# A change to a kernel

A Trainium2 kernel in raw Bass. Each change is traced through the code before it is run; then its result is given, and at the end why.

## The kernel

This version passes the check below. Parts that the changes do not touch are left out, as marked.

~~~python
from contextlib import ExitStack
import numpy as np
import concourse.bass as bass
from concourse import mybir
F32 = mybir.dt.float32
BF16 = mybir.dt.bfloat16
ALU = mybir.AluOpType
ACT = mybir.ActivationFunctionType
AX = mybir.AxisListType
ds = bass.ds
P = 128
B, T, D = 2, 1024, 256
NT = B * T // P
TB = T // P
KC = D // P
GT = 4
NG = NT // GT
LN_EPS = 1e-5
# ... lines 19 to 42 left out
def hold(eng, sem, value, passed):
    eng.wait_ge(sem, value)
    if not isinstance(value, int):
        eng.sem_inc(passed, 1)
class Semaphores:
    def __init__(self, nc, ctx, prefix=""):
        self.nc, self.ctx, self.prefix, self.made = nc, ctx, prefix, []
    def __call__(self, name):
        self.made.append(self.ctx.enter_context(self.nc.semaphore(self.prefix + name)))
        return self.made[-1]
    def clear(self):
        with self.nc.Block() as block:
            @block.gpsimd
            def _(pool):
                for s in self.made:
                    pool.sem_clear(s)
class Count:
    def __init__(self, eng, sem):
        self.eng, self.sem, self.n, self.base = eng, sem, 0, 0
    def step(self, ins):
        ins.then_inc(self.sem, 1)
        self.n += 1
        return ins
    def join(self):
        self.eng.wait_ge(self.sem, self.base + self.n)
    def link(self, ins):
        self.step(ins)
        self.join()
def attention_inputs(nc, K, w_qkv_in, x_in, lam_in):
    X, ident, qk_parts, VA = K.X, K.ident, K.qk_parts, K.VA
    with ExitStack() as ctx:
        sb = lambda n, s, d=F32: ctx.enter_context(nc.sbuf_tensor(n, s, d))
        sem = Semaphores(nc, ctx)
        w = sb("a0_w", [P, KC, 3 * D])
        xn = sb("a0_xn", [P, GT, D])
        xT = sb("a0_xT", [P, KC, GT * P])
        stats = sb("a0_stats", [P, NT, 6])
        mv = sb("a0_mv", [P, NT, 2])
        rstd = sb("a0_rstd", [P, NT])
        mhalf = K.mhalf
# ... lines 83 to 86 left out
        turned = ctx.enter_context(nc.psum_tensor("a0_turned", [P, KC, GT * P], F32))
# ... lines 88 to 90 left out
        s_ident, s_rstd, s_pool, s_dve, s_act = (sem("a0_s_ident"), sem("a0_s_rstd"), sem("a0_s_pool"),
                                                 sem("a0_s_dve"), sem("a0_s_act"))
        s_stat = sem("a0_s_stat")
        s_xn, s_turned, s_xT, s_qk, s_v = sem("a0_s_xn"), sem("a0_s_turned"), sem("a0_s_xT"), sem("a0_s_qk"), sem("a0_s_v")
# ... lines 95 to 97 left out
        block = ctx.enter_context(nc.Block())
# ... lines 99 to 106 left out
            def in_order(g):
                hold(sp, s_lo, 4 * g + 4, K.s_held)
                sp.dma_start(qk_parts.rearrange("j s c t -> c (j s) t")[:, :, ds(g * GT * P, GT * P)],
                             parts[:].rearrange("p j s t -> p (j s) t")).then_inc(s_parts, 16)
                hold(sp, s_parts, 16 * g + 16, K.s_held)
# ... lines 112 to 136 left out
            def in_order(g):
                for j in range(4):
                    hold(pool, s_rest, 4 * g + j + 1, K.s_held)
                    pool.tensor_copy(parts[:, j, 1, :], rest[:, j, :]).then_inc(s_mid, 1)
# ... lines 141 to 147 left out
        def _(dve):
# ... lines 149 to 167 left out
            def normal(g):
                dve.wait_ge(s_turned, g)
                for k in range(GT):
                    dve.tensor_scalar(xn[:, k, :], X[:, ds(g * GT + k, 1), :], mv[:, ds(g * GT + k, 1), 0],
                                      rstd[:, ds(g * GT + k, 1)], ALU.subtract, ALU.mult).then_inc(s_xn, 1)
# ... lines 173 to 191 left out
        def _(act):
            act.wait_ge(s_lame, 1)
            act.activation(lam_s[:, 2:4], lam_s[:, 0:2], ACT.Exp).then_inc(s_lame, 1)
            def in_order(g):
                act.wait_ge(s_turned, g + 1)
                act.wait_ge(s_v, g)
                act.activation(xT[:], turned[:], ACT.Copy).then_inc(s_xT, 1)
                act.wait_ge(s_parts, 16 * g)
                for j in range(4):
                    act.wait_ge(s_qk, 4 * g + j + 1)
                    act.activation(parts[:, j, 0, :], qk_ps[:, j, :], ACT.Copy).then_inc(s_hi, 1)
            in_order(0)
            with act.Fori(1, NG) as g:
                in_order(g)
# ... lines 206 to 232 left out
def attention_heads(nc, K):
# ... lines 234 to 238 left out
    with ExitStack() as ctx:
        sb = lambda n, s, d=F32: ctx.enter_context(nc.sbuf_tensor("a1_" + n, s, d))
        ps = lambda n, s, d=F32: ctx.enter_context(nc.psum_tensor("a1_" + n, s, d))
        sem = Semaphores(nc, ctx, "a1_")
# ... lines 243 to 253 left out
        sq, ms, r = sb("sq", [P, NT, VD0]), sb("ms", [P, NT]), K.rms
        nat, sc, OT, misc = ps("nat", [P, 2, 512]), ps("sc", [P, 3, 512]), ps("OT", [P, T]), ps("misc", [P, 512])
        W, G = K.W_raw, 2 * NWG // H0
# ... lines 257 to 266 left out
        block = ctx.enter_context(nc.Block())
# ... lines 268 to 314 left out
        def _(pool):
# ... lines 316 to 319 left out
            def outputs(h):
# ... lines 321 to 334 left out
            def ternary(h):
# ... lines 336 to 339 left out
                link = lambda ins: (e.step(ins), hold(pool, s_tern, e.base + e.n, K.s_held))
# ... lines 341 to 357 left out
            def period(h):
                if h.next(1).exists():
                    values_of(h.next(1))
                for n in DIAG_CHUNKS:
# ... lines 362 to 364 left out
                    col, last = 0, None
                    for kt, q0, w in PROB_CHUNKS[n]:
                        if q0 == kt * P:
                            v = PT[:, n % 3, :, col:col + P]
                            last = pool.affine_select(out=v, in_=v, compare_op=ALU.is_ge, fill=0.0, base=0,
# ... lines 370 to 386 left out
        def _(dve):
            dve.memset(mpart[:], NEG).then_inc(s_mdve, 1)
            dve.wait_ge(s_mdve, 1)
            def unit_maxima(h, u):
# ... lines 391 to 395 left out
                src = nat[:, u % 2, 0:cnt * w].rearrange("p (a w) -> p a w", a=cnt)
# ... lines 397 to 401 left out
            def split(h):
# ... lines 403 to 416 left out
            def outputs(h):
                dve.wait_ge(s_ons, h.count(2, 2))
                dve.wait_ge(s_tn, h.count(1, 1))
                dve.reciprocal(rec[:], ONS[:, :, :, VD0]).then_inc(s_rec, 1)
                dve.wait_ge(s_rec, h.count(2, 1))
                dve.tensor_scalar(rec[:, :, 2:4], rec[:, :, 2:4], K.neglam[:, 0:1], None, ALU.mult).then_inc(s_rec, 1)
            def squares(h):
                dve.wait_ge(s_sq, h.count(1, 1))
                dve.tensor_reduce(ms[:], sq[:], AX.X, ALU.add).then_inc(s_sum, 1)
                dve.wait_ge(s_sum, h.count(1, 1))
                c = (1.0 - LAMBDA_INIT) ** -2
                dve.tensor_scalar(r[:, :, ds(h.n, 1)].rearrange("p t a -> p (t a)"), ms[:], c / VD0, c * LN_EPS, ALU.mult,
                                  ALU.add).then_inc(s_ms, 1)
            def period(h):
                first, second = h.next(1), h.next(2)
# ... lines 432 to 458 left out
        def _(act):
# ... lines 460 to 467 left out
            def period(h):
                last = h.next(-1)
# ... lines 470 to 489 left out
        def _(pe):
# ... lines 491 to 510 left out
            def maxima(h):
                first, second = h.next(1), h.next(2)
# ... lines 513 to 564 left out
            def period(h):
                last, between = h.next(-1), maxima(h)
# ... lines 567 to 587 left out
            last = Head(0, H0 - 1)
# ... lines 589 to 592 left out
def add_normalised(nc, ctx, K, name, semaphore):
    sb = lambda n, s, d=F32: ctx.enter_context(nc.sbuf_tensor(f"{name}_{n}", s, d))
    sem = lambda n: semaphore(f"{name}_{n}")
    stats, mv, rstd, ys = sb("stats", [P, GT, 6]), sb("mv", [P, GT, 2]), sb("rstd", [P, GT]), sb("ys", [P, GT, D])
    s_stat, s_mv, s_var, s_rstd, s_ys, s_add = (sem("s_stat"), sem("s_mv"), sem("s_var"), sem("s_rstd"), sem("s_ys"),
                                                sem("s_add"))
    class Tail:
        added = s_add
        scaled = s_ys
        def vector(self, dve, y_ps, g, between=None):
            for k in range(GT):
                dve.bn_stats(stats[:, k, :], y_ps[:, k, :]).then_inc(s_stat, 1)
            hold(dve, s_stat, GT * g + GT, K.s_held)
            for k in range(GT):
                dve.bn_aggr(mv[:, k, :], stats[:, k, :]).then_inc(s_mv, 1)
# ... lines 608 to 610 left out
            dve.wait_ge(s_add, g)
            for k in range(GT):
                dve.tensor_scalar(ys[:, k, :], y_ps[:, k, :], mv[:, k, 0:1], rstd[:, k:k + 1], ALU.subtract,
                                  ALU.mult).then_inc(s_ys, 1)
        def gpsimd(self, pool, g):
            hold(pool, s_mv, GT * g + GT, K.s_held)
            hold(pool, s_ys, GT * g, K.s_held)
            pool.tensor_scalar(rstd[:], mv[:, :, 1], LN_EPS, None, ALU.add).then_inc(s_var, 1)
            pool.wait_ge(s_var, g + 1)
            pool.tensor_tensor(rstd[:], rstd[:], K.mhalf[:, 0:GT], ALU.pow).then_inc(s_rstd, 1)
            pool.wait_ge(s_ys, GT * g + GT)
            x = K.X[:, ds(g * GT, GT), :]
            pool.tensor_tensor(x, x, ys[:], ALU.add).then_inc(s_add, 1)
    return Tail()
def attention_output(nc, K):
    DIFF = K.DIFF
    with ExitStack() as ctx:
        sb = lambda n, s, d=F32: ctx.enter_context(nc.sbuf_tensor(n, s, d))
        sem = Semaphores(nc, ctx)
        r = K.rms
        dn = sb("a2_dn", [P, GT, D])
        dT = sb("a2_dT", [P, KC, GT * P])
# ... lines 633 to 644 stand in the diff
            def scaled(g):
                dve.wait_ge(s_turned, g)
                for k in range(GT):
                    dve.tensor_tensor(dn[:, k, :].rearrange("p (h d) -> p h d", h=H0),
                                      DIFF[:, ds(g * GT + k, 1), :, :].rearrange("p t h d -> p (t h) d"),
                                      r[:, ds(g * GT + k, 1), :].rearrange("p t (h a) -> p (t h) a", a=1)
                                      .broadcast_to([P, H0, VD0]), ALU.mult).then_inc(s_dn, 1)
            def in_order(g, last=False):
                if not last:
                    scaled(g + 1)
                dve.wait_ge(s_y, g + 1)
                tail.vector(dve, y_ps, g)
            scaled(0)
            in_order(0)
            with dve.Fori(1, NG - 1) as g:
                in_order(g)
            in_order(NG - 1, last=True)
        @block.gpsimd
        def _(pool):
            def in_order(g):
                tail.gpsimd(pool, g)
            in_order(0)
            with pool.Fori(1, NG) as g:
# ... lines 668 to 680 stand in the diff
                pe.wait_ge(s_dn, GT * g + GT)
                pe.wait_ge(s_dT, g)
                for k in range(GT):
                    for m in range(KC):
                        ins = pe.transpose(turned[:, m, k * P:(k + 1) * P], dn[:, k, m * P:(m + 1) * P], K.ident[:])
                ins.then_inc(s_turned, 1)
            def in_order(g, last=False):
                pe.wait_ge(s_dT, g + 1)
                pe.wait_ge(tail.scaled, GT * g)
                for k in range(GT):
                    for m in range(KC):
                        ins = pe.matmul(y_ps[:, k, :], dT[:, m, k * P:(k + 1) * P], K.w_proj[:, m, :],
                                        start=(m == 0), stop=(m == KC - 1))
# ... lines 694 to 704 stand in the diff
    K.lam_in, K.neglam = sb("lam_in", [P, 4, HD0]), sb("neglam", [P, 1])
    K.QS, K.KS = sb("QS", [P, 3, 2, B * T], BF16), sb("KS", [P, 3, 2, B * T], BF16)
    K.rms = sb("rms", [P, NT, H0])
    K.W_raw = sb("W_raw", [P, 2 * NWG, WG])
    K.s_ffn = ctx.enter_context(nc.semaphore("s_ffn"))
    K.qk_parts = nc.dram_tensor("qk_parts", [4, 3, P, B * T], BF16, kind="Internal").ap()
TOPK = T // 8
S = B * TOPK
# ... lines 713 to 721 left out
def route(nc, K, w):
    HS, ET, SEL = K.HS, K.ET, K.SEL
    with ExitStack() as ctx:
        sb = lambda n, s, d=F32: ctx.enter_context(nc.sbuf_tensor(n, s, d))
        ps = lambda n, s, d=F32: ctx.enter_context(nc.psum_tensor(n, s, d))
        sem = Semaphores(nc, ctx)
        stats, mv, rstd = sb("b0_stats", [P, NT, 6]), sb("b0_mv", [P, NT, 2]), sb("b0_rstd", [P, NT])
# ... lines 729 to 735 left out
        before = sb("b0_before", [P, P])
# ... lines 737 to 744 left out
        (s_st, s_mv, s_rstd, s_hs, s_sc, s_spr, s_srow, s_hit, s_tot, s_sel, s_rank, s_rc, s_e, s_et, s_etc, s_g, s_gc, s_pool,
         s_cst) = (
            sem("b0_" + n) for n in "st mv rstd hs sc spr srow hit tot sel rank rc e et etc g gc pool cst".split())
        brow, s_brow, s_bt = sb("b0_brow", [H1 + KV1, 2, HD1]), sem("b0_brow_s"), sem("b0_bt")
        ctx.callback(sem.clear)
        block = ctx.enter_context(nc.Block())
        @block.sync
        def _(sp):
            load_routed(sp, K, w, ROUTED_LOADS[:1])
            hh = HD1 // 2
            for r0, n, src in ((0, H1, w["bq"]), (H1, KV1, w["bk"])):
                rows = src.rearrange("(h d) -> h d", d=HD1)
                sp.dma_start(brow[r0:r0 + n, 0, :], rows).then_inc(s_brow, 16)
                sp.dma_start(brow[r0:r0 + n, 1, 0:hh], rows[:, hh:HD1]).then_inc(s_brow, 16)
                sp.dma_start(brow[r0:r0 + n, 1, hh:HD1], rows[:, 0:hh]).then_inc(s_brow, 16)
            load_routed(sp, K, w, ROUTED_LOADS[1:])
# ... lines 761 to 835 left out
        def _(act):
            act.wait_ge(s_bt, 1)
            for k, dst in enumerate((K.b_qk, K.b_qk_sw)):
                act.activation(dst[:], r_ps[:, 128 * (k + 1):128 * (k + 1) + H1 + KV1], ACT.Copy).then_inc(s_bt, 1)
            for q in range(4):
                act.wait_ge(s_et, q + 1)
                act.activation(ET[:, 4 * q:4 * q + 4, :], et_ps[:, 4 * q:4 * q + 4, :], ACT.Copy).then_inc(s_etc, 1)
# ... lines 843 to 881 left out
def routed_ffn(nc, K):
    XS, ROPE = K.XS, K.ROPE
    NQ = H1 + KV1
    with ExitStack() as ctx:
        sb = lambda n, s, d=F32: ctx.enter_context(nc.sbuf_tensor(n, s, d))
        ps = lambda n, s, d=F32: ctx.enter_context(nc.psum_tensor(n, s, d))
        sem = Semaphores(nc, ctx)
        sq = sb("b1_sq", [P, B, D])
        rs = sb("b1_rs", [P, B])
        h = sb("b1_h", [P, B, D])
        hT = sb("b1_hT", [P, KC, S])
# ... lines 893 to 907 left out
        y_ps = ps("b1_y", [P, B, D])
# ... lines 909 to 912 left out
        block = ctx.enter_context(nc.Block())
# ... lines 914 to 949 left out
        def _(dve):
# ... lines 951 to 965 left out
            def outputs(g):
                dve.wait_ge(s_o, g + 1)
                dve.tensor_copy(aT[:, 2 * g:2 * g + 2, :].rearrange("p h s -> p (h s)"), o_ps[:]).then_inc(s_oc, 1)
# ... lines 969 to 1042 left out
        def _(pe):
            turn_h(pe, 0)
            pe.wait_ge(s_hT, 1)
            for u in range(NQ):
                if u in (0, H1):
                    pe.wait_ge(K.s_loaded["w_q" if u == 0 else "w_k"], 16)
                W = K.w_q if u < H1 else K.w_k
# ... lines 1050 to 1081 left out
            def turn(g):
                pe.wait_ge(s_pn, g + 1)
                if g >= 1:
                    pe.wait_ge(s_ptc, g)
                for e in range(2):
                    for n in range(3):
                        ins = pe.transpose(t_ps[:, e, n * P:(n + 1) * P], prob[:, g % 2, e, n * P:(n + 1) * P],
                                           K.ident[:])
                ins.then_inc(s_pt, 1)
# ... lines 1091 to 1137 left out
def routed_output(nc, K):
    with ExitStack() as ctx:
        sem = Semaphores(nc, ctx)
        y_ps = ctx.enter_context(nc.psum_tensor("b2_y", [P, 2, GT, D], F32))
        out = ctx.enter_context(nc.sbuf_tensor("b2_out", [P, GT, D], F32))
        s_y, s_o = sem("b2_y_"), sem("b2_o_")
        tail = add_normalised(nc, ctx, K, "b2t", sem)
        ctx.callback(sem.clear)
        block = ctx.enter_context(nc.Block())
        @block.tensor
        def _(pe):
            for g in range(NG):
                if g >= 2:
                    pe.wait_ge(s_o, GT * (g - 1))
                for k in range(GT):
                    t = g * GT + k
                    ins = pe.matmul(y_ps[:, g % 2, k, :], K.ET[:, t, :], K.GX[:, t // TB, :], start=True, stop=True)
                ins.then_inc(s_y, 1)
        @block.vector
        def _(dve):
            for g in range(NG):
                dve.wait_ge(s_y, g + 1)
                dve.wait_ge(tail.scaled, GT * g)
                for k in range(GT):
                    t = g * GT + k
                    dve.scalar_tensor_tensor(out=out[:, k, :], in0=K.HS[:, t, :], scalar=K.NSEL[:, t:t + 1],
                                             in1=y_ps[:, g % 2, k, :], op0=ALU.mult, op1=ALU.add).then_inc(s_o, 1)
                dve.wait_ge(s_o, GT * g + GT)
                tail.vector(dve, out, g)
        @block.gpsimd
        def _(pool):
            for g in range(NG):
                tail.gpsimd(pool, g)
# ... lines 1171 to 1180 left out
    sb = lambda n, s, d=F32: ctx.enter_context(nc.sbuf_tensor(n, s, d))
    K.w_q, K.w_k, K.w_v = sb("w_q", [P, KC, H1 * HD1]), sb("w_k", [P, KC, KV1 * HD1]), sb("w_v", [P, KC, KV1 * HD1])
    K.w_o = sb("w_o", [P, H1 * HD1 // P, D])
    K.w_gate, K.w_up, K.w_down = sb("w_gate", [P, KC, FF1]), sb("w_up", [P, KC, FF1]), sb("w_down", [P, FF1 // P, D])
    K.w_router, K.ln1, K.ln2, K.b_v = sb("w_router", [P, D]), sb("ln1", [P, D]), sb("ln2", [P, D]), sb("b_v", [P, KV1 * HD1])
    K.rope_tab = sb("rope_tab", [P, TB, 2 * HD1])
    K.routed = dict(w_router=K.w_router, ln1=K.ln1, rope_tab=K.rope_tab, w_q=K.w_q, w_k=K.w_k, b_v=K.b_v, w_v=K.w_v, w_o=K.w_o,
                    ln2=K.ln2, w_gate=K.w_gate, w_up=K.w_up, w_down=K.w_down)
    K.s_loaded = {n: ctx.enter_context(nc.semaphore("loaded_" + n)) for n in ROUTED_LOADS}
    K.b_qk, K.b_qk_sw = sb("b_qk", [P, H1 + KV1]), sb("b_qk_sw", [P, H1 + KV1])
    K.HS, K.ET = sb("HS", [P, NT, D]), sb("ET", [P, NT, P])
    K.SCORE, K.SEL, K.NSEL = sb("SCORE", [P, NT]), sb("SEL", [P, NT]), sb("NSEL", [P, NT])
    K.XS, K.GX, K.ROPE = sb("XS", [P, B, D + 1]), sb("GX", [P, B, D]), sb("ROPE", [P, 2, S])
STEPS, H2, HD2, NMEM, MD = 3, 8, 128, 256, 128
MC = NMEM // P
ROUNDS = 3
def memory_products(nc, K, w):
    with ExitStack() as ctx:
        sb = lambda n, s, d=F32: ctx.enter_context(nc.sbuf_tensor("c0_" + n, s, d))
        sem = Semaphores(nc, ctx, "c0_")
        mem, WkT, WvT, WoT, Wq = K.memory, K.WkT, K.WvT, K.WoT, K.Wq
        stats, mv, rstd, mn, mnT = (sb("stats", [P, MC, 6]), sb("mv", [P, MC, 2]), sb("rstd", [P, MC]),
# ... lines 1203 to 1210 left out
        s_st, s_pool, s_rs, s_mn, s_T, s_mT, s_kv, s_kvc, s_pr, s_prc, s_beta, s_trs, s_t = (
            sem(n) for n in "st pool rs mn T mT kv kvc pr prc beta trs t".split())
        ctx.callback(sem.clear)
        block = ctx.enter_context(nc.Block())
        @block.sync
        def _(sp):
            load_memory(sp, K, w)
# ... lines 1218 to 1296 left out
def memory_attention(nc, K):
    NR = ROUNDS
    UNITS = len(UNIT_TILES)
# ... lines 1300 to 1303 left out
    SCORE_BANKS, TURN_BANKS = 3, 2
    LAST = NR + 2
    tile_of, step_of, unit_at, before = UNIT_TILES, [], {}, []
# ... lines 1307 to 1312 left out
    outputs, output_end, k, n, p = {}, [], 0, 0, 0
# ... lines 1314 to 1330 left out
    with ExitStack() as ctx:
        sb = lambda n, s, d=F32: ctx.enter_context(nc.sbuf_tensor("c1_" + n, s, d))
        ps = lambda n, s: ctx.enter_context(nc.psum_tensor("c1_" + n, s, F32))
        sem = Semaphores(nc, ctx, "c1_")
        xs, hT, ys = sb("xs", [P, 2, D]), sb("hT", [P, 2, KC, P]), sb("ys", [P, 2, D])
# ... lines 1336 to 1341 left out
        ystat, ymv, yr, ynm = sb("ystat", [P, 2, 6]), sb("ymv", [P, 2, 2]), sb("yr", [P, 2]), sb("ynm", [P, 2])
        z_ps, T_ps, y_ps, h_ps = ps("z", [P, SCORE_BANKS, 512]), ps("T", [P, TURN_BANKS, 512]), ps("y", [P, 2, 512]), ps("h", [P, 512])
        s_ra, s_rp = [sem(f"ra{r}") for r in range(NR + 1)], [sem(f"rp{r}") for r in range(NR + 1)]
        (s_z, s_zc, s_max, s_first, s_tau0, s_stat, s_chain, s_tau, s_T, s_w, s_xs, s_hps, s_hT, s_y, s_yst, s_yp, s_yr, s_ys,
         s_add) = (sem(n) for n in "z zc max first tau0 stat chain tau T w xs hps hT y yst yp yr ys add".split())
        ctx.callback(sem.clear)
        block = ctx.enter_context(nc.Block())
        def split(i, h):
            return R[:, slot(i), h // 2, :].rearrange("p (n e) -> p n e", e=2)[:, :, h % 2]
# ... lines 1351 to 1361 left out
        def wait_slot(eng, i):
            if step_of[i] == 0 and slot_of[tile_of[i]][1] is not None:
                eng.wait_ge(s_y, finish.index(slot_of[tile_of[i]][1]) + 1)
# ... lines 1365 to 1367 left out
            else:
                eng.wait_ge(s_ra[r], by_act(i, r) + act_heads(i, r).index(h) + 1)
        @block.sync
# ... lines 1371 to 1377 stand in the diff
                tile, step = tile_of[i], step_of[i]
                if step == 0:
                    pe.wait_ge(s_hT, KC * (tile + 1))
                for b in banks:
# ... lines 1382 to 1386 left out
                    for e in range(2):
                        h = 2 * b + e
                        for m in range(2):
                            L, G = (hT[:, tile % 2, m, :], K.M) if step == 0 else (weights(i, h, m), K.G)
                            ins = pe.matmul(z_ps[:, n % SCORE_BANKS, e * NMEM:(e + 1) * NMEM], L, G[:, m, h, :], start=(m == 0), stop=(m == 1))
                    ins.then_inc(s_z, 1)
            def transposes(i, banks):
                for b in banks:
# ... lines 1395 to 1403 left out
                    ins.then_inc(s_T, 1)
            def products(some):
                for k, n in some:
                    i = unit_at[finish[k], STEPS - 1]
                    if n == 0:
                        pe.wait_ge(s_w, 4 * i + 4)
                        if k >= 2:
                            pe.wait_ge(s_ys, k - 1)
                    h, m = divmod(n, MC)
                    ins = pe.matmul(y_ps[:, k % 2, 0:D], weights(i, h, m), K.VO[:, m, h, :], start=(n == 0), stop=(n == 15))
                    if n == 15:
                        ins.then_inc(s_y, 1)
            def turn(tile):
                pe.wait_ge(s_xs, tile + 1)
                if tile >= 1:
                    pe.wait_ge(s_hT, KC * tile)
                for m in range(KC):
                    ins = pe.transpose(h_ps[:, m * P:(m + 1) * P], xs[:, tile % 2, m * P:(m + 1) * P], K.ident[:])
                ins.then_inc(s_hps, 1)
# ... lines 1423 to 1436 left out
        def _(act):
# ... lines 1438 to 1445 left out
            def squares(i):
                for b in range(4):
                    n = 4 * i + b
                    act.wait_ge(s_T, n + 1)
                    act.activation(R[:, slot(i), b, :], T_ps[:, n % TURN_BANKS, :], ACT.Square).then_inc(s_w, 1)
# ... lines 1451 to 1512 left out
        def _(dve):
# ... lines 1514 to 1560 left out
            def next_thresholds(p):
# ... lines 1562 to 1584 left out
                if p - LAST >= 0:
                    last = min(p - LAST, UNITS - 1)
# ... lines 1587 to 1591 left out
            for p in range(FIRST, END):
                first = first_threshold(p - 1) if exists(p - 1) else iter(())
                for r in range(NR):
# ... lines 1595 to 1597 left out
                    if r == 0 and p - 1 in output_end:
                        k = output_end.index(p - 1)
                        dve.wait_ge(s_y, k + 1)
                        dve.bn_stats(ystat[:, k % 2, :], y_ps[:, k % 2, 0:D]).then_inc(s_yst, 1)
                    if r == 1 and p - 1 in output_end:
                        k = output_end.index(p - 1)
                        dve.wait_ge(s_yst, 2 * k + 1)
                        if k >= 2:
                            dve.wait_ge(s_yr, k - 1)
                        dve.bn_aggr(ymv[:, k % 2, :], ystat[:, k % 2, :]).then_inc(s_yst, 1)
                    if r == 1 and p - 2 in output_end:
                        k = output_end.index(p - 2)
                        dve.wait_ge(s_ys, k + 1)
                        dve.tensor_tensor(K.X[:, finish[k], :], K.X[:, finish[k], :], ys[:, k % 2, :], ALU.add).then_inc(s_add, 1)
                    if r == 1 and p + 2 in begin:
# ... lines 1613 to 1615 left out
                        dve.tensor_scalar(xs[:, tile % 2, :], K.X[:, tile, :], K.x_mean[:, tile:tile + 1],
                                          K.x_rstd[:, tile:tile + 1], ALU.subtract, ALU.mult).then_inc(s_xs, 1)
# ... lines 1618 to 1620 left out
                if exists(p):
                    for n, _ in enumerate(largest(p)):
# ... lines 1623 to 1627 left out
UNIT_TILES = (0, 1, 2, 3, 4, 5, 0, 1, 2, 3, 6, 7, 5, 0, 2, 1, 6, 7, 3, 4, 5, 8, 6, 9, 10, 4, 11, 7, 12, 8, 9, 13, 14, 10, 11, 15, 12, 9,
              13, 14, 11, 15, 10, 8, 13, 12, 14, 15)
ROOT_SLOPE, ROOT_AT_0 = 0.5 * 8.0 ** -0.5, 0.5 * 8.0 ** 0.5
# ... lines 1631 to 1637 stand in the diff
def alloc_memory_inputs(nc, ctx, K):
    sb = lambda n, s, d=F32: ctx.enter_context(nc.sbuf_tensor(n, s, d))
    K.memory, K.WkT, K.WvT = sb("memory", [P, MC, MD]), sb("WkT", [P, H2 * HD2]), sb("WvT", [P, H2 * HD2])
    K.WoT, K.Wq = sb("WoT", [P, H2, D]), sb("Wq", [P, H2, D])
    K.g_mem, K.b_mem, K.beta = sb("g_mem", [P, 1]), sb("b_mem", [P, 1]), sb("beta", [P, H2])
    K.s_mem = ctx.enter_context(nc.semaphore("s_mem"))
def load_memory(sp, K, w):
    row = lambda a, n_: a.rearrange("(a n) -> a n", a=1).broadcast_to([P, n_])
    col = lambda a, m=0: a.rearrange("(p a) -> p a", a=1)[m * P:(m + 1) * P, :]
    K.MEM_LOADS = 0
    for dst, src in ((K.memory[:], w["memory"].rearrange("(c p) d -> p c d", p=P)), (K.g_mem[:], col(w["g_mem"])),
# ... lines 1649 to 1651 left out
                     *((dst[:, m:m + 1], col(w[n], m)) for dst, n in ((K.g_state, "g_state"), (K.b_state, "b_state"))
                       for m in range(KC))):
        sp.dma_start(dst, src).then_inc(K.s_mem, 16)
        K.MEM_LOADS += 1
FF3, WG = 1024, 64
HC = FF3 // P
NWG = D * FF3 // P // WG
# ... lines 1659 to 1860 stand in the diff
                     w[name].rearrange("(c p) n -> p c n", p=P)).then_inc(K.s_ffn, 16)
class Shared:
    pass
def sandwich(nc, w, out):
    K = Shared()
    with ExitStack() as ctx:
        sb = lambda n, s, d=F32: ctx.enter_context(nc.sbuf_tensor(n, s, d))
        K.X, K.ident, K.ident_bf, K.mask = (sb("X", [P, NT, D]), sb("ident", [P, P]), sb("ident_bf", [P, P], BF16),
                                            sb("mask", [P, P], BF16))
# ... lines 1870 to 1876 stand in the diff
            alloc_attention(nc, stage, K)
            K.w_proj_in = w["L0_attn_Wproj"]
            attention_inputs(nc, K, w["L0_attn_Wqkv"], w["L0_attn_x"], [w["L0_attn_lambda_" + n] for n in ("q1", "k1", "q2", "k2")])
            attention_heads(nc, K)
            attention_output(nc, K)
        with ExitStack() as stage:
            alloc_routed(nc, stage, K)
# ... lines 1884 to 1887 left out
        with ExitStack() as stage:
            alloc_memory(nc, stage, K)
            with ExitStack() as inputs:
                alloc_memory_inputs(nc, inputs, K)
# ... lines 1892 to 1899 stand in the diff
    from concourse.bass_utils import run_bass_kernel_spmd
    layouts = dict(inputs)
    for n in ("Wk", "Wv", "Wo"):
        layouts[f"L1_attn_{n}T"] = np.asarray(layouts.pop("L1_attn_" + n)).T
# ... lines 1904 to 1914 left out
~~~

## The check

Each version is built for the chip and then run in the instruction-level simulator with its race detector on. The run must end, and the outputs must be finite and agree with the reference within bounds. A version can fail by a data race, a semaphore race, a deadlock, NaN or inf, wrong values, a read of memory that it has not written, or a refusal by the build. The simulator fills memory that was never written with NaN and refuses most reads of bytes that still belong to an earlier tile. The race detector takes semaphore waits and drains, with what follows from them, as order. Queue order serves between TensorE's matmuls and transposes, except in the row-tile case below; on another engine it does not order a compute instruction's write after an earlier compute instruction's read, whatever the distance. It also counts as data races, when nothing orders them, two engines on one PSUM bank and 32-partition quadrant, reads included; two matmuls from different row tiles of one tiling mode into one bank and quadrant; and two Pool instructions in which different Q7 cores both read or both write the same 16 partitions, the cores being counted from each operand's start partition. A wait on an engine's compute instruction covers its earlier compute instructions. Most reads of SBUF or PSUM bytes last written under another tensor's name are refused, padding included.

## Change 1, to the kernel above

~~~diff
--- before.py
+++ after.py
@@ -633,12 +633,18 @@
         turned = ctx.enter_context(nc.psum_tensor("a2_turned", [P, KC, GT * P], F32))
         y_ps = ctx.enter_context(nc.psum_tensor("a2_y", [P, GT, D], F32))
         s_dn, s_turned, s_dT, s_y = sem("a2_dn_"), sem("a2_turned_"), sem("a2_dT_"), sem("a2_y_")
+        s_wT, s_wc = sem("a2_wT_"), sem("a2_wc_")
+        W_T = sb("a2_W_T", [P, 2, 2 * HC * P])
+        w_ps = ctx.enter_context(nc.psum_tensor("a2_w", [P, 4, 512], F32))
+        W1T, W2T = W_T[:, 0].rearrange("p (m f) -> p m f", m=KC), W_T[:, 1].rearrange("p (u d) -> p u d", u=HC)
+        BLOCKS = ((0, 1, 2), (3, 4, 5), (6, 7), ())
         tail = add_normalised(nc, ctx, K, "a2t", sem)
         ctx.callback(sem.clear)
         block = ctx.enter_context(nc.Block())
         @block.sync
         def _(sp):
-            sp.dma_start(K.ternary, K.W_raw[:]).then_inc(K.s_ternary, 16)
+            sp.wait_ge(s_wc, 8)
+            sp.dma_start(K.ternary, W_T[:]).then_inc(K.s_ternary, 16)
             sp.wait_ge(K.s_ternary, 16)
         @block.vector
         def _(dve):
@@ -668,13 +674,18 @@
                 in_order(g)
         @block.scalar
         def _(act):
-            def in_order(g):
+            def copy_d(g):
                 act.wait_ge(s_turned, g + 1)
                 act.wait_ge(s_y, g)
                 act.activation(dT[:], turned[:], ACT.Copy).then_inc(s_dT, 1)
-            in_order(0)
-            with act.Fori(1, NG) as g:
-                in_order(g)
+            copy_d(0)
+            for g in range(NG):
+                if g + 1 < NG:
+                    copy_d(g + 1)
+                for q in BLOCKS[g]:
+                    act.wait_ge(s_wT, q + 1)
+                    dst = W1T[:, :, q * 256:(q + 1) * 256] if q < 4 else W2T[:, 2 * (q - 4):2 * (q - 4) + 2, :]
+                    act.activation(dst, w_ps[:, q % 4, :].rearrange("p (m r) -> p m r", m=2), ACT.Copy).then_inc(s_wc, 1)
         @block.tensor
         def _(pe):
             def turn(g):
@@ -694,11 +705,22 @@
                 ins.then_inc(s_y, 1)
                 if not last:
                     turn(g + 1)
+            w1 = K.W_raw[:, 0:NWG, :].rearrange("p (c g) k -> p c (g k)", c=HC)
+            w2 = K.W_raw[:, NWG:2 * NWG, :].rearrange("p (c g) k -> p c (g k)", c=KC)
+            def turn_weights(q):
+                if q >= 4:
+                    pe.wait_ge(s_wc, q - 3)
+                for a in range(2):
+                    for b in range(2):
+                        src = (w1[:, 2 * q + b, a * P:(a + 1) * P] if q < 4 else
+                               w2[:, b, (2 * (q - 4) + a) * P:(2 * (q - 4) + a + 1) * P])
+                        ins = pe.transpose(w_ps[:, q % 4, (2 * a + b) * P:(2 * a + b + 1) * P], src, K.ident[:])
+                ins.then_inc(s_wT, 1)
             turn(0)
-            in_order(0)
-            with pe.Fori(1, NG - 1) as g:
-                in_order(g)
-            in_order(NG - 1, last=True)
+            for g in range(NG):
+                in_order(g, last=(g == NG - 1))
+                for q in BLOCKS[g]:
+                    turn_weights(q)
 def alloc_attention(nc, ctx, K):
     sb = lambda n, s, d=F32: ctx.enter_context(nc.sbuf_tensor(n, s, d))
     K.VA, K.w_proj, K.DIFF = sb("VA", [P, NT, H0, 2 * VD0]), sb("w_proj", [P, KC, D]), sb("DIFF", [P, NT, H0, VD0])
@@ -1371,7 +1393,7 @@
         def _(sp):
             sp.wait_ge(s_z, 4 * (begin[-1] + 1))
             sp.wait_ge(K.s_ternary, 16)
-            sp.dma_start(K.W_nat[:].rearrange("p n g k -> p (n g) k"), K.ternary).then_inc(K.s_ternary, 16)
+            sp.dma_start(K.W_T[:], K.ternary).then_inc(K.s_ternary, 16)
         @block.tensor
         def _(pe):
             def scores(i, banks):
@@ -1631,7 +1653,7 @@
 RELAX = 0.4
 def alloc_memory(nc, ctx, K):
     sb = lambda n, s, d=F32: ctx.enter_context(nc.sbuf_tensor(n, s, d))
-    K.M = K.W_nat[:].rearrange("p n g k -> p (n g k)").rearrange("p (m h n) -> p m h n", m=2, h=H2)
+    K.M = K.W_T[:].rearrange("p m (h n) -> p m h n", h=H2)
     K.G, K.VO = sb("mem_G", [P, 2, H2, NMEM]), sb("mem_VO", [P, 2, H2, D])
     K.g_state, K.b_state = sb("g_state", [P, KC]), sb("b_state", [P, KC])
     K.x_mean, K.x_rstd = sb("x_mean", [P, NT]), sb("x_rstd", [P, NT])
@@ -1659,202 +1681,205 @@
 RMS3_EPS = float(np.finfo(np.float32).eps)
 THRESHOLD = 0.5 + 2.0 ** -9
 TERN_STEPS = 16
-def turned_weights(nc, K):
-    with ExitStack() as ctx:
-        sb = lambda n, s, d=F32: ctx.enter_context(nc.sbuf_tensor("d0_" + n, s, d))
-        sem = Semaphores(nc, ctx, "d0_")
-        W = K.W_nat
-        stats, mv, rstd = sb("stats", [P, NT, 6]), K.ffn_mv, K.ffn_rstd
-        turned = ctx.enter_context(nc.psum_tensor("d0_turned", [P, 8, 512], F32))
-        s_T, s_c, s_st, s_pool = (sem(n) for n in "T c st pool".split())
-        ctx.callback(sem.clear)
-        block = ctx.enter_context(nc.Block())
-        @block.scalar
-        def _(act):
-            for q in range(8):
-                act.wait_ge(s_T, q + 1)
-                if q < 4:
-                    act.activation(K.W1T[:, :, q * 256:(q + 1) * 256], turned[:, q, :].rearrange("p (m r) -> p m r", m=KC),
-                                   ACT.Copy).then_inc(s_c, 1)
-                else:
-                    act.activation(K.W2T[:, 2 * (q - 4):2 * (q - 4) + 2, :], turned[:, q, :].rearrange("p (u r) -> p u r", u=2),
-                                   ACT.Copy).then_inc(s_c, 1)
-        @block.gpsimd
-        def _(pool):
-            c = Count(pool, s_pool)
-            pool.wait_ge(s_st, 2 * NT)
-            c.link(pool.tensor_scalar(rstd[:], mv[:, :, 1], LN_EPS, None, ALU.add))
-            c.link(pool.tensor_tensor(rstd[:], rstd[:], K.mhalf[:], ALU.pow))
-        @block.vector
-        def _(dve):
-            for t in range(NT):
-                dve.bn_stats(stats[:, t, :], K.X[:, t, :]).then_inc(s_st, 1)
-            dve.wait_ge(s_st, NT)
-            for t in range(NT):
-                dve.bn_aggr(mv[:, t, :], stats[:, t, :]).then_inc(s_st, 1)
-        @block.tensor
-        def _(pe):
-            pe.wait_ge(K.s_ternary, 32)
-            w1 = W[:, 0].rearrange("p (c g) k -> p c (g k)", c=HC)
-            w2 = W[:, 1].rearrange("p (c g) k -> p c (g k)", c=KC)
-            for q in range(4):
-                for m in range(KC):
-                    for r in range(2):
-                        ins = pe.transpose(turned[:, q, (2 * m + r) * P:(2 * m + r + 1) * P], w1[:, 2 * q + r, m * P:(m + 1) * P],
-                                           K.ident[:])
-                ins.then_inc(s_T, 1)
-            for q in range(4):
-                for u in range(2):
-                    for m in range(KC):
-                        ins = pe.transpose(turned[:, 4 + q, (2 * u + m) * P:(2 * u + m + 1) * P],
-                                           w2[:, m, (2 * q + u) * P:(2 * q + u + 1) * P], K.ident[:])
-                ins.then_inc(s_T, 1)
 def ternary_ffn(nc, K, out):
+    H2BUFS = 4
     with ExitStack() as ctx:
         sb = lambda n, s, d=F32: ctx.enter_context(nc.sbuf_tensor("d1_" + n, s, d))
         sem = Semaphores(nc, ctx, "d1_")
         ps = lambda n, s: ctx.enter_context(nc.psum_tensor("d1_" + n, s, F32))
-        mv, rstd = K.ffn_mv, K.ffn_rstd
+        xstat, xmv, xr = sb("xstat", [P, GT, 6]), sb("xmv", [P, GT, 2]), sb("xr", [P, GT])
         xn, xT = sb("xn", [P, GT, D]), sb("xT", [P, KC, GT * P])
-        r, hT, h2, acc = sb("r", [P, 2, 512]), sb("hT", [P, HC, 512]), sb("h2", [P, 2, 512]), sb("acc", [P, 512])
-        ones, rs, y = sb("ones", [P, 1]), sb("rs", [P, GT]), sb("y", [P, GT, D])
+        r, hT, h2, acc = sb("r", [P, 3, 512]), sb("hT", [P, HC, 512]), sb("h2", [P, H2BUFS, 512]), sb("acc", [P, 512])
+        ystat, ymv, yr, ys = sb("ystat", [P, GT, 6]), sb("ymv", [P, GT, 2]), sb("yr", [P, GT]), sb("ys", [P, GT, D])
+        ones = sb("ones", [P, 1])
         turned, h_ps, y_ps, ms_ps = ps("turned", [P, KC, 512]), ps("h", [P, 3, 512]), ps("y_", [P, GT, D]), ps("ms", [P, 512])
-        s_xn, s_T, s_xT, s_h, s_r, s_sq, s_h2, s_acc, s_y, s_ms, s_rs, s_ysc, s_out, s_cst = (
-            sem(n) for n in "xn T xT h r sq h2 acc y ms rs ysc out cst".split())
-        tail = add_normalised(nc, ctx, K, "d1t", sem)
+        (s_cst, s_xst, s_xmv, s_xv, s_xr, s_xn, s_T, s_xT, s_h, s_r, s_sq, s_h2, s_acc, s_y, s_ms, s_yst, s_ymv, s_yv, s_yc, s_yr,
+         s_ys, s_add, s_out) = (sem(n) for n in "cst xst xmv xv xr xn T xT h r sq h2 acc y ms yst ymv yv yc yr ys add out".split())
         block = ctx.enter_context(nc.Block())
+        LAST = NG - 1
+        y_at = lambda g, k: turned[:, 0, 0:D] if (g, k) == (LAST, GT - 1) else y_ps[:, k, :]
+        factors = lambda g: ((0, GT),) if g < LAST else ((0, GT - 1), (GT - 1, GT))
         @block.sync
         def _(sp):
             rows = out.rearrange("b (t p) d -> p (b t) d", p=P)
-            def in_order(g):
-                hold(sp, tail.added, g + 1, K.s_held)
-                sp.dma_start(rows[:, ds(g * GT, GT), :], K.X[:, ds(g * GT, GT), :]).then_inc(s_out, 16)
-            in_order(0)
-            with sp.Fori(1, NG) as g:
-                in_order(g)
-            sp.wait_ge(s_out, 16 * NG)
+            for g in range(NG):
+                for n, (a, b) in enumerate(factors(g)):
+                    sp.wait_ge(s_add, g + n + 1)
+                    sp.dma_start(rows[:, g * GT + a:g * GT + b, :], K.X[:, g * GT + a:g * GT + b, :]).then_inc(s_out, 16)
+            sp.wait_ge(s_out, 16 * (NG + 1))
         @block.gpsimd
         def _(pool):
+            def x_root(g):
+                pool.wait_ge(s_xmv, GT * g + GT)
+                pool.wait_ge(s_xn, GT * g)
+                pool.tensor_scalar(xr[:], xmv[:, :, 1], LN_EPS, None, ALU.add).then_inc(s_xv, 1)
+                pool.wait_ge(s_xv, g + 1)
+                pool.tensor_tensor(xr[:], xr[:], K.mhalf[:, 0:GT], ALU.pow).then_inc(s_xr, 1)
+            def y_root(g, n):
+                a, b = factors(g)[n]
+                pool.wait_ge(s_yv, g + n + 1)
+                pool.tensor_scalar(yr[:, a:b], yr[:, a:b], LN_EPS * RMS3_EPS, None, ALU.add).then_inc(s_yc, 1)
+                pool.wait_ge(s_yc, g + n + 1)
+                pool.tensor_tensor(yr[:, a:b], yr[:, a:b], K.mhalf[:, a:b], ALU.pow).then_inc(s_yr, 1)
+            def add(g, a, b):
+                pool.wait_ge(s_ys, GT * g + b)
+                x = K.X[:, g * GT + a:g * GT + b, :]
+                pool.tensor_tensor(x, x, ys[:, a:b, :], ALU.add).then_inc(s_add, 1)
             pool.memset(ones[:], 1.0).then_inc(s_cst, 1)
-            def in_order(g):
+            x_root(0)
+            x_root(1)
+            for g in range(NG):
+                if g > 0:
+                    y_root(g - 1, 0)
                 for u in range(1, HC):
                     pool.wait_ge(s_h2, HC * g + u + 1)
                     if u >= 2:
                         pool.wait_ge(s_acc, (HC - 1) * g + u - 1)
-                    pool.tensor_tensor(acc[:], acc[:], h2[:, u % 2, :], ALU.add).then_inc(s_acc, 1)
-                pool.wait_ge(s_rs, 2 * g + 1)
-                pool.tensor_tensor(rs[:], rs[:], K.mhalf[:, 0:GT], ALU.pow).then_inc(s_rs, 1)
-                tail.gpsimd(pool, g)
-            in_order(0)
-            with pool.Fori(1, NG) as g:
-                in_order(g)
+                    pool.tensor_tensor(acc[:], acc[:], h2[:, u % H2BUFS, :], ALU.add).then_inc(s_acc, 1)
+                    if g > 0 and u == 3:
+                        add(g - 1, 0, GT)
+                if g + 2 < NG:
+                    x_root(g + 2)
+            y_root(LAST, 0)
+            y_root(LAST, 1)
+            add(LAST, 0, GT - 1)
         @block.vector
         def _(dve):
-            def normal(g):
-                dve.wait_ge(s_T, g)
+            def row_stats(g):
                 for k in range(GT):
-                    dve.tensor_scalar(xn[:, k, :], K.X[:, ds(g * GT + k, 1), :], mv[:, ds(g * GT + k, 1), 0],
-                                      rstd[:, ds(g * GT + k, 1)], ALU.subtract, ALU.mult).then_inc(s_xn, 1)
-            def squares(g):
-                dve.wait_ge(s_y, g)
+                    dve.bn_stats(xstat[:, k, :], K.X[:, g * GT + k, :]).then_inc(s_xst, 1)
+                dve.wait_ge(s_xst, GT * g + GT)
+                for k in range(GT):
+                    dve.bn_aggr(xmv[:, k, :], xstat[:, k, :]).then_inc(s_xmv, 1)
+            def normal(g, k):
+                if k == 0:
+                    dve.wait_ge(s_xr, g + 1)
+                    dve.wait_ge(s_T, g)
+                dve.tensor_scalar(xn[:, k, :], K.X[:, g * GT + k, :], xmv[:, k, 0:1], xr[:, k:k + 1], ALU.subtract,
+                                  ALU.mult).then_inc(s_xn, 1)
+            def square(g, u):
+                dve.wait_ge(s_r, HC * g + u + 1)
+                if u == 0:
+                    dve.wait_ge(s_y, GT * g)
+                dve.tensor_tensor(hT[:, u, :], h_ps[:, u % 3, :], r[:, u % 3, :], ALU.mult).then_inc(s_sq, 1)
+            def y_stats(g, a, b):
+                for k in range(a, b):
+                    dve.wait_ge(s_y, GT * g + (max(k + 1, 2) if g == LAST else 2 * (k // 2) + 2))
+                    dve.bn_stats(ystat[:, k, :], y_at(g, k)).then_inc(s_yst, 1)
+                dve.wait_ge(s_yst, GT * g + b)
+                for k in range(a, b):
+                    dve.bn_aggr(ymv[:, k, :], ystat[:, k, :]).then_inc(s_ymv, 1)
+            def factor(g, n):
+                a, b = factors(g)[n]
+                dve.wait_ge(s_ms, g + 1)
+                dve.wait_ge(s_ymv, GT * g + b)
+                dve.scalar_tensor_tensor(yr[:, a:b], ms_ps[:, a:b], LN_EPS / FF3, ymv[:, a:b, 1], ALU.mult,
+                                         ALU.add).then_inc(s_yv, 1)
+            def scaled(g, n, a, b):
+                dve.wait_ge(s_yr, g + n + 1)
+                dve.wait_ge(s_add, g)
+                for k in range(a, b):
+                    dve.tensor_scalar(ys[:, k, :], y_at(g, k), ymv[:, k, 0:1], yr[:, k:k + 1], ALU.subtract,
+                                      ALU.mult).then_inc(s_ys, 1)
+            row_stats(0)
+            for k in range(GT):
+                normal(0, k)
+            row_stats(1)
+            for g in range(NG):
                 for u in range(HC):
-                    dve.wait_ge(s_r, HC * g + u + 1)
-                    dve.tensor_tensor(hT[:, u, :], r[:, u % 2, :], r[:, u % 2, :], ALU.mult).then_inc(s_sq, 1)
-            def outputs(g):
-                dve.wait_ge(s_y, g + 1)
-                dve.wait_ge(s_ms, g + 1)
-                dve.tensor_scalar(rs[:], ms_ps[:, 0:GT], 1.0 / FF3, RMS3_EPS, ALU.mult, ALU.add).then_inc(s_rs, 1)
-                dve.wait_ge(s_rs, 2 * g + 2)
-                dve.wait_ge(tail.scaled, GT * g)
-                for k in range(GT):
-                    dve.tensor_scalar(y[:, k, :], y_ps[:, k, :], rs[:, k:k + 1], None, ALU.mult).then_inc(s_ysc, 1)
-                dve.wait_ge(s_ysc, GT * g + GT)
-                tail.vector(dve, y, g)
-            normal(0)
-            def in_order(g):
-                normal(g + 1)
-                squares(g)
-                outputs(g)
-            in_order(0)
-            with dve.Fori(1, NG - 1) as g:
-                in_order(g)
-            squares(NG - 1)
-            outputs(NG - 1)
+                    square(g, u)
+                    if g == 0 and u < GT:
+                        normal(1, u)
+                    if g > 0 and u == 0:
+                        factor(g - 1, 0)
+                    if g > 0 and u == 2:
+                        scaled(g - 1, 0, 0, 2)
+                    if g > 0 and u == 3:
+                        scaled(g - 1, 0, 2, 4)
+                if g + 2 < NG:
+                    row_stats(g + 2)
+                if g < LAST:
+                    y_stats(g, 0, 2)
+                if g + 2 < NG:
+                    for k in range(GT):
+                        normal(g + 2, k)
+                if g < LAST:
+                    y_stats(g, 2, GT)
+            for n, (a, b) in enumerate(factors(LAST)):
+                y_stats(LAST, a, b)
+                factor(LAST, n)
+                if n == 0:
+                    scaled(LAST, 0, a, b)
+            scaled(LAST, 1, GT - 1, GT)
+            dve.wait_ge(s_ys, GT * NG)
+            dve.wait_ge(s_add, NG)
+            x = K.X[:, NT - 1, :]
+            dve.tensor_tensor(x, x, ys[:, GT - 1, :], ALU.add).then_inc(s_add, 1)
         @block.scalar
         def _(act):
             def copy_x(g):
                 act.wait_ge(s_T, g + 1)
                 act.wait_ge(s_h, HC * g)
                 act.activation(xT[:], turned[:], ACT.Copy).then_inc(s_xT, 1)
-            def hidden(g):
+            copy_x(0)
+            for g in range(NG):
                 act.wait_ge(s_ms, g)
                 for u in range(HC + 1):
                     if u < HC:
                         act.wait_ge(s_h, HC * g + u + 1)
-                        if u >= 2:
-                            act.wait_ge(s_sq, HC * g + u - 1)
-                        act.activation(r[:, u % 2, :], h_ps[:, u % 3, :], ACT.Relu).then_inc(s_r, 1)
+                        act.wait_ge(s_sq, HC * g + max(u - 2, 0))
+                        act.activation(r[:, u % 3, :], h_ps[:, u % 3, :], ACT.Relu).then_inc(s_r, 1)
                     if u >= 1:
                         n = u - 1
                         act.wait_ge(s_sq, HC * g + n + 1)
-                        if n >= 3:
-                            act.wait_ge(s_acc, (HC - 1) * g + n - 2)
-                        act.activation(h2[:, n % 2, :] if n else acc[:], hT[:, n, :], ACT.Square).then_inc(s_h2, 1)
-            copy_x(0)
-            def in_order(g):
-                hidden(g)
-                copy_x(g + 1)
-            in_order(0)
-            with act.Fori(1, NG - 1) as g:
-                in_order(g)
-            hidden(NG - 1)
+                        if n > H2BUFS:
+                            act.wait_ge(s_acc, (HC - 1) * g + n - H2BUFS)
+                        act.activation(h2[:, n % H2BUFS, :] if n else acc[:], hT[:, n, :], ACT.Square).then_inc(s_h2, 1)
+                if g < LAST:
+                    copy_x(g + 1)
         @block.tensor
         def _(pe):
             def turn(g):
-                pe.wait_ge(s_xn, GT * g + GT)
                 pe.wait_ge(s_xT, g)
                 for k in range(GT):
+                    pe.wait_ge(s_xn, GT * g + k + 1)
                     for m in range(KC):
                         ins = pe.transpose(turned[:, m, k * P:(k + 1) * P], xn[:, k, m * P:(m + 1) * P], K.ident[:])
                 ins.then_inc(s_T, 1)
             def first(g):
                 pe.wait_ge(s_xT, g + 1)
                 for u in range(HC):
-                    pe.wait_ge(s_r, HC * g + max(u - 2, 0))
+                    pe.wait_ge(s_sq, HC * g + max(u - 2, 0))
                     for m in range(KC):
                         ins = pe.matmul(h_ps[:, u % 3, :], K.W1T[:, m, u * P:(u + 1) * P], xT[:, m, :], start=(m == 0),
                                         stop=(m == KC - 1))
                     ins.then_inc(s_h, 1)
             def second(g):
-                pe.wait_ge(s_ysc, GT * g)
-                pe.wait_ge(s_sq, HC * g + HC)
+                pe.wait_ge(s_ys, GT * g)
                 for k in range(GT):
                     for u in range(HC):
-                        ins = pe.matmul(y_ps[:, k, :], hT[:, u, k * P:(k + 1) * P], K.W2T[:, u, :], start=(u == 0),
+                        if k == 0:
+                            pe.wait_ge(s_sq, HC * g + u + 1)
+                        ins = pe.matmul(y_at(g, k), hT[:, u, k * P:(k + 1) * P], K.W2T[:, u, :], start=(u == 0),
                                         stop=(u == HC - 1))
-                ins.then_inc(s_y, 1)
-                pe.wait_ge(s_acc, (HC - 1) * (g + 1))
-                pe.wait_ge(s_rs, 2 * g)
-                for k in range(GT):
-                    ins = pe.matmul(ms_ps[:, k:k + 1], acc[:, k * P:(k + 1) * P], ones[:], start=True, stop=True)
-                ins.then_inc(s_ms, 1)
+                    ins.then_inc(s_y, 1)
+                    if k == 1:
+                        pe.wait_ge(s_acc, (HC - 1) * (g + 1))
+                        pe.wait_ge(s_yv, g)
+                        for n in range(GT):
+                            ins = pe.matmul(ms_ps[:, n:n + 1], acc[:, n * P:(n + 1) * P], ones[:], start=True, stop=True)
+                        ins.then_inc(s_ms, 1)
             pe.wait_ge(s_cst, 1)
+            pe.wait_ge(K.s_ternary, 32)
             turn(0)
-            def in_order(g):
+            for g in range(NG):
                 first(g)
-                turn(g + 1)
+                if g < LAST:
+                    turn(g + 1)
                 second(g)
-            in_order(0)
-            with pe.Fori(1, NG - 1) as g:
-                in_order(g)
-            first(NG - 1)
-            second(NG - 1)
-def alloc_ffn(nc, ctx, K):
-    sb = lambda n, s, d=F32: ctx.enter_context(nc.sbuf_tensor(n, s, d))
-    K.W1T, K.W2T = sb("W1T", [P, KC, FF3]), sb("W2T", [P, HC, D])
-    K.ffn_mv, K.ffn_rstd = sb("ffn_mv", [P, NT, 2]), sb("ffn_rstd", [P, NT])
 def alloc_ffn_inputs(nc, ctx, K):
-    K.W_nat = ctx.enter_context(nc.sbuf_tensor("W_nat", [P, 2, NWG, WG], F32))
+    K.W_T = ctx.enter_context(nc.sbuf_tensor("W_T", [P, 2, 2 * HC * P], F32))
+    K.W1T, K.W2T = K.W_T[:, 0].rearrange("p (m f) -> p m f", m=KC), K.W_T[:, 1].rearrange("p (u d) -> p u d", u=HC)
 def load_ffn(sp, K, w):
     for n, (name, c) in enumerate((("W_fc", HC), ("W_proj", KC))):
         sp.dma_start(K.W_raw[:, n * NWG:(n + 1) * NWG, :].rearrange("p (c g) k -> p c (g k)", c=c),
@@ -1870,7 +1895,7 @@
         K.mhalf = sb("mhalf", [P, NT])
         K.s_held = ctx.enter_context(nc.semaphore("s_held"))
         K.s_ternary = ctx.enter_context(nc.semaphore("s_ternary"))
-        K.ternary = nc.dram_tensor("ternary", [P, 2 * NWG, WG], F32, kind="Internal").ap()
+        K.ternary = nc.dram_tensor("ternary", [P, 2, 2 * HC * P], F32, kind="Internal").ap()
         part = lambda prefix: {n[len(prefix):]: a for n, a in w.items() if n.startswith(prefix)}
         K.w_memory, K.w_ffn = part("L1_attn_"), part("L1_ffn_")
         with ExitStack() as stage:
@@ -1892,8 +1917,6 @@
                 memory_products(nc, K, K.w_memory)
             memory_attention(nc, K)
         with ExitStack() as stage:
-            alloc_ffn(nc, stage, K)
-            turned_weights(nc, K)
             ternary_ffn(nc, K, out)
 def kernel(**inputs):
     import concourse.bacc as bacc
~~~

### Trace

1. Hunks in order.
 - attention_output setup: adds `s_wT`, `s_wc`, `a2_W_T` [P,2,2048], PSUM `a2_w` (4 banks) and `BLOCKS`. The sync DMA now sends `W_T` after `s_wc` 8.
 - Its scalar block: unrolled, `copy_d(g+1)` ahead of the weight copies.
 - Its tensor block: unrolled, adds `turn_weights(q)`.
 - memory_attention: the DMA lands in `K.W_T`. alloc_memory: `K.M` becomes a view of `K.W_T`.
 - `turned_weights` and `alloc_ffn` are removed. `ternary_ffn` is rewritten: statistics per group, `h*relu(h)`, `h2` with 4 slots, `r` with 3, a folded scale, and the last row block in `turned`.
 - sandwich: `K.ternary` is [P,2,2048], and two calls are dropped.

2. PSUM in a2: `turned` 2x512 fp32 is 2 banks, `y_ps` 4x256 is 2, `w_ps` is 4. That makes exactly 8, all bank-aligned. In ternary_ffn: 2 + 3 + 2 + 1 = 8. `a2_W_T` adds 16 KiB beside the small a2 tiles. The printed persistent tiles (VA 32, QS and KS 48, W_raw, X and DIFF 16 each) stay far below the roughly 208 KiB. Both fit.

3. Are the weight transposes placed right? For q=1, a=1, b=0 the source is `w1[:, 2, 128:256]`, written at column 256. The copy reads it as m=1, r=0..127 and puts it at `W1T[:,1,256:384]`, f block 2, half 1: right. For q=5, a=1, b=1 the source is `w2[:,1,3*P:4*P]`, written at column 384, which goes to `W2T[:,3,128:256]`: right. Both destinations are [P,2,256]. The DRAM tensor and both W_T tiles are [P,2,2048], so W1T and W2T come back with the same layout.

4. Can `w_ps` be overwritten or deadlock? q=4 waits `s_wc` 1, the copy of q=0 out of bank 0; q=7 waits 4. Scalar at g=0: `copy_d(1)` waits `s_turned` 2 and `s_y` 1, both issued by PE in `in_order(0)` before q=0..2. Copies 0..2 bring `s_wc` to 3. PE g=1: `s_dT` 2 is met, then q=3, 4, 5 need at most 2. Scalar g=1 needs `s_turned` 3 and `s_y` 2, already ahead of q=3. PE g=2 needs 3 and 4, and copy 3 follows q=3. Scalar g=3 has no weight copy. `s_wc` reaches 8 and the DMA goes. No cycle.

5. Who writes `K.W_T` before PE reads it? The a2 DMA finishes at `s_ternary` 16. The second one, after `s_z` shows the last reads of `K.M`, raises it to 32. The removed `turned_weights` carried `pe.wait_ge(K.s_ternary, 32)`; the new PE block has the same wait before `turn(0)`. `K.M` and W1T are one tensor name. Closed.

6. Single buffers `xstat`, `xmv`, `xr`. Does `row_stats(1)` overwrite `xmv` while `normal(0,k)` reads it on the same engine? `dve.wait_ge(s_xst, 8)` waits on bn_stats issued after those normals, so they are covered. `xstat` for group 1 follows `s_xr` 1, which follows `s_xmv` 4. `x_root(1)` waits `s_xn` 4 before writing `xr`. At g=1, `row_stats(3)` follows `normal(2)`, which waited `s_xr` 3; its bn_aggr waits `s_xst` 16. Ordered.

7. Hidden pipeline. PE u=3 writes h bank 0 after `s_sq` 8g+1, and that square followed the Relu through `s_r`. At u=0 it needs all earlier squares. `r[u%3]` at u=3 waits the same count. `hT` write at u=0 waits `s_y` 4g for PE; the Scalar reads of old `hT` precede Relu(g,0), which `s_r` 8g+1 covers. `h2`: n=5 reuses slot 1 after `s_acc` 7g+1. n=4 reuses last group's slot 0, and `s_ms` g at the top implies `s_acc` 7g. The `acc` overwrite at n=0 also follows `s_ms` g.

8. Output half, middle trip g=1 on Vector. `square(1,0)` needs `s_r` 9 and `s_y` 4. `factor(0,0)` needs `s_ms` 1 and `s_ymv` 4 and makes `s_yv` 1. Pool `y_root(0,0)` stands first in its group and makes `s_yr` 1. `scaled(0,0,0,2)` after u=2 and `(2,4)` after u=3 give `s_ys` 4. Pool `add(0)` at its u=3 needs `s_ys` 4. Vector needs only `s_yr` 1 and `s_add` 0 there, so no cycle. PE `second(1)` needs `s_ys` 4, and its ms matmuls need `s_acc` 14 and `s_yv` 1. `y_stats(1,0,2)` waits `s_y` 6: bank 0 is complete while PE moves to the ms bank and bank 1. `normal(3)` needs `s_xr` 4, from `x_root(3)`, which needs `s_xmv` 16 and `s_xn` 12, both earlier. It also needs `s_T` 3, from `turn(2)`, which stands before `second(1)`.

9. Same-engine reuse of `ystat`, `ymv`, `yr`. `factor` waits `s_ymv` 4g+4 before the next bn_stats. bn_aggr of the next group waits `s_yst` of bn_stats issued after `scaled`. `factor(g)` writes `yr` after an `s_ymv` wait that covers the earlier `scaled`. `ys` is reused only after `s_add` g. All hold.

10. Last group, g=3. Does `y_stats` for k=2 read a bank PE is writing? It waits `s_y` 15, and k=3 goes to `turned[:,0,0:256]`, so bank 1 is quiet. `turned` was last read by `copy_x(3)`, and PE passed `s_xT` 4 in `first(3)`. k=0 and k=1 both wait 14. The Trainium skill's PSUM page states collisions per bank and quadrant; no such pair is left here.

11. Tail counts. `factor(3,0)` gives `s_yv` 4, `y_root` gives `s_yr` 4, `scaled` gives `s_ys` 15. `factor(3,1)` needs `s_ymv` 16 and gives `s_yv` 5, then `s_yr` 5 and `s_ys` 16. Pool `add(3,0,3)` needs 15 and gives `s_add` 4. Can two engines' increments of `s_add` cross? Vector waits `s_add` 4 before its own, so 5 is always last. Sync waits 1, 2, 3, 4, 5 and sends five DMAs, matching `16 * (NG + 1)`. The fourth DMA reads rows up to 14 while Vector changes row 15 only.

12. Values. The old result is (y-m)*rs*(rs²·var+LN)^-½, equal to (y-m)*(var+LN/rs²)^-½ with 1/rs² = ms/FF3 + RMS3_EPS. The new code forms `ms*LN_EPS/FF3 + var`, then adds `LN_EPS*RMS3_EPS`: the same. `h_ps*r` equals relu². The product and `factor` each take one PSUM input, which the skill's PSUM page allows for Vector. Pool operands are all SBUF.

13. Forecast: pass. The riskiest access is the last row block's use of `turned` together with `s_add` incremented by two engines. `first(3)`'s wait on `s_xT` 4 closes the former, and `dve.wait_ge(s_add, NG)` the latter. Residual doubt lies in unprinted lines that might still use the old name `W_nat`.

Verdict before the run: it passes the check (chance of passing: 87 in 100).

### Result

The version passed the check. It also gave the right result on a Trainium2 chip.

## Why change 1 passed

A near version failed with a data race:

~~~text
PsumBankConflict: PSUM bank conflict (core 0): DVE READ(d1_y_) and the earlier PE WRITE(d1_y_) both use PSUM bank 5, partitions 0-31, and nothing orders them: the earlier instruction is PE instruction #5596 and engine DVE is only synchronized with PE instructions through #5588.
Prior Instruction I-19087 :  PE Matmult out=[dt.float32@d1_y__set+256:[[1024, 128], [1, 256]]] in=[dt.float32@W_T_set+3840:[[4096, 128], [1, 256]], dt.float32@d1_hT_set+3712:[[4096, 128], [1, 128]]] start_tensor_calc=False stop_tensor_calc=True tile_size=(128, 128) tile_position=(0, 0)  update:S[d1_y]++1
[cut]
~~~

From that version to this one:

~~~diff
--- before.py
+++ after.py
@@ -1698,4 +1698,5 @@
         block = ctx.enter_context(nc.Block())
         LAST = NG - 1
+        y_at = lambda g, k: turned[:, 0, 0:D] if (g, k) == (LAST, GT - 1) else y_ps[:, k, :]
         factors = lambda g: ((0, GT),) if g < LAST else ((0, GT - 1), (GT - 1, GT))
         @block.sync
@@ -1764,6 +1765,6 @@
             def y_stats(g, a, b):
                 for k in range(a, b):
-                    dve.wait_ge(s_y, GT * g + k + 1)
-                    dve.bn_stats(ystat[:, k, :], y_ps[:, k, :]).then_inc(s_yst, 1)
+                    dve.wait_ge(s_y, GT * g + (max(k + 1, 2) if g == LAST else 2 * (k // 2) + 2))
+                    dve.bn_stats(ystat[:, k, :], y_at(g, k)).then_inc(s_yst, 1)
                 dve.wait_ge(s_yst, GT * g + b)
                 for k in range(a, b):
@@ -1779,5 +1780,5 @@
                 dve.wait_ge(s_add, g)
                 for k in range(a, b):
-                    dve.tensor_scalar(ys[:, k, :], y_ps[:, k, :], ymv[:, k, 0:1], yr[:, k:k + 1], ALU.subtract,
+                    dve.tensor_scalar(ys[:, k, :], y_at(g, k), ymv[:, k, 0:1], yr[:, k:k + 1], ALU.subtract,
                                       ALU.mult).then_inc(s_ys, 1)
             row_stats(0)
@@ -1860,5 +1861,5 @@
                         if k == 0:
                             pe.wait_ge(s_sq, HC * g + u + 1)
-                        ins = pe.matmul(y_ps[:, k, :], hT[:, u, k * P:(k + 1) * P], K.W2T[:, u, :], start=(u == 0),
+                        ins = pe.matmul(y_at(g, k), hT[:, u, k * P:(k + 1) * P], K.W2T[:, u, :], start=(u == 0),
                                         stop=(u == HC - 1))
                     ins.then_inc(s_y, 1)
~~~

The easiest break is Vector reading `y_ps` while TensorE is still filling it. Each `y_ps[:, k, :]` is 256 fp32, so k=0,1 share one 2 KiB bank and k=2,3 the next. A wait on block k alone leaves its bank partner open when k is 0 or 2.

The near version waited `GT * g + k + 1`. Its message shows a Vector read of `d1_y_` against the PE write at +256. The operands `W_T` +3840 (2048 + 7·256) and `d1_hT` +3712 (7·512 + 128) make that write k=1, u=7. PE was synchronized through #5588 and the write is #5596, exactly the eight matmuls of k=1 later. The read is likely the bn_stats of k=0. The group is not named.

Now `2 * (k // 2) + 2` waits 4g+2 for k=0,1 and 4g+4 for k=2,3. In the last group `max(k + 1, 2)` gives 14, 14, 15, 16, and `y_at` puts block 3 in `turned[:, 0, 0:D]`. So the statistics and `scaled` of block 2 never meet a write of block 3 in their bank. `first(3)`'s wait for `s_xT` 4 covers the last Scalar read of `turned`.

The deciding rule is the check's bank and quadrant rule. The Trainium skill's PSUM page states the same hazard for the chip, even at disjoint columns. The near version on the chip: not run.

The trace in hindsight. The forecast was right. Steps 8 and 10 decided it: `s_y` 6 for group 1's first pair, and 14, 14, 15 in the last group with block 3 in `turned`. Step 12's algebra, step 11's final counts (`s_yv` 5, `s_ys` 16, `s_add` 5) and step 4's `s_wc` waits also hold. The pass settles step 13's doubt about a leftover `W_nat`, and the space estimate in step 2, which relied partly on sizes whose constants are not printed. Step 13 stressed `turned` and `s_add`; the near run shows that the bank-pair wait in `y_stats` was an equally real risk.

To carry over. When a per-tile semaphore lets Vector start on matmul outputs early, group the tiles by 2 KiB PSUM bank and 32-partition quadrant and check that each wait covers every write to that bank and quadrant still to come that does not itself wait for Vector's read, or that the late tile lies in another bank or quadrant.
